# A change to a kernel

A Trainium2 kernel in Tile for eight cores. Each change is traced through the code before it is run; then its result is given, and at the end why.

## The inputs

From the reference program:

~~~python
kernel_name = 'mk_flamingo_gated_d1_seqx_r4_ab7b42'
~~~

The reference program's inputs, by name, type and shape, before any split over the cores:

~~~text
x: bfloat16 [4, 512, 1024]
ctx_4096: bfloat16 [4, 64, 1024]
mask_BxSxS2_ff0: bfloat16 [4, 512, 64]
g_xattn: bfloat16 [1]
g_ffn: bfloat16 [1]
L0_xattn_wq: bfloat16 [1024, 4096]
L0_xattn_wk: bfloat16 [1024, 1024]
L0_xattn_wv: bfloat16 [1024, 1024]
L0_xattn_wo: bfloat16 [4096, 1024]
L0_ffn_weight: bfloat16 [1024, 1024]
L0_ffn_bias: bfloat16 [1024]
L0_ffn_gate_w: bfloat16 [8, 1024]
L0_ffn_in_channel_scale: bfloat16 [8, 1024]
L0_ffn_out_channel_scale: bfloat16 [8, 1024]
~~~

## The kernel

This version passes the check below.

~~~python
import numpy as np
from concourse import mybir, bass
from concourse.libnrt import ArmIdentity
from concourse.kernels.custom_comms.operand import get_peer_info
BF = mybir.dt.bfloat16
F32 = mybir.dt.float32
AF = mybir.ActivationFunctionType
OP = mybir.AluOpType
AX = mybir.AxisListType
ET = mybir.EngineType
_B = ("core_a", "core_b")
def input_shard_spec():
    return {
        "x": (_B, None, None),
        "ctx_4096": (_B, None, None),
        "mask_BxSxS2_ff0": (_B, None, None),
        "L0_xattn_wq": (None, "hbm"),
        "L0_xattn_wk": (None, "hbm"),
        "L0_xattn_wv": (None, "hbm"),
        "L0_xattn_wo": ("hbm", None),
        "L0_ffn_weight": (("core_a", "core_b", "hbm"), None),
    }
_PA = {}
def _peer(arm, r):
    if not _PA:
        for k in range(128):
            a = ArmIdentity(k, n=128)
            _PA[a.logical] = a.pa
    return get_peer_info(arm.pa, _PA[arm.logical - arm.logical % 8 + r])
def _send(cc, arm, dst_rank, dst, src, sem):
    p = _peer(arm, dst_rank)
    cc.remote_dma(dst, src, remote_sem=sem, pid=p.peer_pid, routing_id=p.peer_routing_id, dma_engine_mask=p.peer_dma_mask)
def _incs(arm, dst_rank):
    return bin(_peer(arm, dst_rank).peer_dma_mask).count("1")
def _tables():
    inv = 1.0 / 10000.0 ** (np.arange(0, 128, 2, dtype=np.float32) / np.float32(128))
    ang = np.arange(512, dtype=np.float32)[:, None] * inv[None, :].astype(np.float32)
    return np.cos(ang), np.sin(ang)
def kernel(tc, ins, outs):
    nc = tc.nc
    out = outs[0]
    x = ins["x"][0]
    ctx = ins["ctx_4096"][0]
    mask = ins["mask_BxSxS2_ff0"][0]
    wq, wk, wv, wo = (ins["L0_xattn_" + n] for n in ("wq", "wk", "wv", "wo"))
    wf = ins["L0_ffn_weight"]
    GROUPS = [list(range(8))]
    cos, sin = _tables()
    import ml_dtypes
    bf = ml_dtypes.bfloat16
    qtab = np.stack([np.tile(cos.T, (2, 1)), np.tile(-sin.T, (2, 1)), np.tile(sin.T, (2, 1))], 1)
    qtab_d = nc.inline_tensor(np.ascontiguousarray(qtab.astype(np.float32)).astype(bf), name="qtab")
    s = np.float32(1.0 / np.sqrt(128.0))
    ktab = np.stack([cos[:64] * s, cos[:64] * s, -sin[:64] * s, sin[:64] * s], 1).astype(np.float32)
    ktab_d = nc.inline_tensor(np.ascontiguousarray(ktab), name="ktab")
    ident_d = nc.inline_tensor(np.eye(128, dtype=np.float32).astype(bf), name="identb")
    from contextlib import ExitStack
    with ExitStack() as es:
        ent = es.enter_context
        cst = ent(tc.sbuf_pool(name="cst", bufs=1))
        wrk = ent(tc.sbuf_pool(name="wrk", bufs=2))
        w4 = ent(tc.sbuf_pool(name="w4", bufs=10))
        psB = ent(tc.psum_pool(name="psB", bufs=8))
        bank = lambda shape, dt=F32: psB.tile(shape, dt, name="b", tag="b")
        T = lambda shape, name, dt=BF: cst.tile(shape, dt, name=name)
        rx = [T([128, 1024], "rx%d" % c) for c in range(2)]
        PIECES = [(c, 256 * q, 256) for c in range(2) for q in range(4)]
        gat = [T([128, 8, w], "gat%d" % i) for i, (c, lo, w) in enumerate(PIECES)]
        gall = [g[:, :, :] for g in gat]
        gslot = lambda i, r: gat[i][:, r, :]
        wT = T([128, 8, 8, 128], "wT")
        cc = ent(tc.collective(replica_groups=GROUPS, shared_outs=[rx[0][:], rx[1][:], wT[:]] + gall, sems=11))
        sem_rx, sem_gat, sem_w = cc.sems[0:2], cc.sems[2:10], cc.sems[10]
        nh = T([128, 1], "nh", F32)
        nc.vector.memset(nh[:], -0.5)
        nc.scalar.activation(wrk.tile([128, 1], F32, name="rs")[:], nh[:], AF.Exp)
        hf_a = nc.scalar.snap(nc.scalar.partition_id() % 2)
        hf_v = nc.vector.snap(nc.vector.partition_id() % 2)
        ident = T([128, 128], "ident")
        x_t = [wrk.tile([128, 1024], BF, name="xt", bufs=4) for t in range(4)]
        ctx_t = T([64, 1024], "ctx_t")
        W4 = lambda shape, name: w4.tile(shape, BF, name=name, tag="w4")
        wk_t = [W4([128, 4, 512], "wk%d" % j) for j in range(2)]
        wv_t = [W4([128, 4, 512], "wv%d" % j) for j in range(2)]
        wq_t = [W4([128, 8, 256], "wq%d" % j) for j in range(6)]
        wo_t = {}
        qtab_t = T([128, 2, 3, 256], "qtab_t")
        ktab_t = T([64, 4, 64], "ktab_t", F32)
        mask_t = T([128, 4, 64], "mask_t")
        xo_t = [T([128, 1024], "xo%d" % c) for c in range(2)]
        wf_t = T([128, 1024], "wf_t")
        gw_t = T([8, 1024], "gw_t")
        ics_t = T([40, 512], "ics_t")
        ocs_t = T([40, 512], "ocs_t")
        exd = [T([128, 2, 32], "exd%d" % c) for c in range(2)]
        bias_t = T([128, 1024], "bias_t")
        g_t = T([128, 2], "g_t")
        wq_r = wq.rearrange("(k p) n -> p k n", p=128)
        L, L2 = nc.sync.dma_start, nc.scalar.dma_start
        wk_r = wk.rearrange("(k p) n -> p k n", p=128)
        wv_r = wv.rearrange("(k p) n -> p k n", p=128)
        wo_r = wo.rearrange("(h p) n -> p h n", p=128)
        def load_wq(j):
            if j >= 6:
                wq_t.append(W4([128, 8, 256], "wq%d" % j))
            L(out=wq_t[j][:], in_=wq_r[:, :, 256 * j:256 * (j + 1)])
        def load_tab(c):
            for i in range(2):
                off = c * 256 + (hf_s * 128 if i == 0 else 128 - hf_s * 128)
                L(out=qtab_t[:, c, :, i * 128:(i + 1) * 128], in_=qtab_d[:, :, bass.ds(off, 128)])
        def load_mask():
            L(out=ktab_t[:], in_=ktab_d[:, :, :])
            for c in range(2):
                for i in range(2):
                    off = c * 256 + (hf_s * 128 if i == 0 else 128 - hf_s * 128)
                    L(out=mask_t[:, 2 * c + i, :], in_=mask[bass.ds(off, 128), :])
        def load_wo(j):
            wo_t[j] = W4([128, 2, 1024], "wo%d" % j)
            L(out=wo_t[j][:], in_=wo_r[:, 2 * j:2 * j + 2, :])
        L(out=x_t[0][:], in_=x[0:128, :])
        L2(out=x_t[1][:], in_=x[128:256, :])
        L(out=ident[:], in_=ident_d[:, :])
        load_wq(0)
        pid_s = nc.sync.partition_id()
        hf_s = nc.sync.snap(pid_s % 2)
        load_wq(1)
        L(out=x_t[2][:], in_=x[256:384, :])
        L(out=x_t[3][:], in_=x[384:512, :])
        load_tab(0)
        L(out=ctx_t[:], in_=ctx)
        load_wq(2)
        load_tab(1)
        for q in range(2):
            L(out=wk_t[q][:], in_=wk_r[:, 4 * q:4 * q + 4])
        for q in range(2):
            L(out=wv_t[q][:], in_=wv_r[:, 4 * q:4 * q + 4])
        load_wq(3)
        load_mask()
        for j in range(4, 6):
            load_wq(j)
        L2(out=g_t[:, 0:1], in_=ins["g_xattn"][None, :].to_broadcast([128, 1]))
        L2(out=g_t[:, 1:2], in_=ins["g_ffn"][None, :].to_broadcast([128, 1]))
        def load_late():
            L(out=wf_t[:], in_=wf[:, :])
            L(out=bias_t[:], in_=ins["L0_ffn_bias"][None, :].to_broadcast([128, 1024]))
            for h in range(2):
                L(out=ocs_t[32 * h:32 * h + 8, :], in_=ins["L0_ffn_out_channel_scale"][:, 512 * h:512 * h + 512])
            for j in range(6, 8):
                load_wq(j)
            for j in range(4):
                load_wo(j)
            L(out=gw_t[:], in_=ins["L0_ffn_gate_w"][:, :])
            for h in range(2):
                L(out=ics_t[32 * h:32 * h + 8, :], in_=ins["L0_ffn_in_channel_scale"][:, 512 * h:512 * h + 512])
            for c in range(2):
                L(out=xo_t[c][:], in_=x[bass.ds(c * 256 + hf_s * 128, 128), :])
        tg = T([128, 2], "tg", F32)
        def tanh_g():
            ga = T([128, 2], "ga", F32)
            gs = T([128, 2], "gs", F32)
            nc.vector.tensor_scalar(ga[:], g_t[:], -1.0, None, OP.mult)
            nc.vector.tensor_tensor(ga[:], ga[:], g_t[:], OP.max)
            nc.scalar.activation(ga[:], ga[:], AF.Exp, scale=-2.0)
            nc.vector.tensor_scalar(gs[:], g_t[:], 0.0, 2.0, OP.is_ge, OP.mult)
            nc.vector.tensor_scalar(gs[:], gs[:], -1.0, None, OP.add)
            nc.vector.tensor_scalar(tg[:], ga[:], 1.0, None, OP.add)
            nc.vector.reciprocal(tg[:], tg[:])
            nc.vector.tensor_scalar(ga[:], ga[:], -1.0, 1.0, OP.mult, OP.add)
            nc.vector.tensor_tensor(tg[:], tg[:], ga[:], OP.mult)
            nc.vector.tensor_tensor(tg[:], tg[:], gs[:], OP.mult)
        def transpose8(src, rows=128):
            hv = [bank([128, 4, rows], BF) for h in range(2)]
            for k in range(8):
                nc.tensor.transpose(hv[k // 4][:, k % 4, :], src[:, k * 128:(k + 1) * 128], ident[0:rows, 0:rows])
            return hv
        def evict8(hv, dst):
            nc.scalar.copy(dst[:, 0:4, :], hv[0][:])
            nc.vector.tensor_copy(dst[:, 4:8, :], hv[1][:])
        xnT = [[T([128, 4, 256], "xnT%d_%d" % (c, h)) for h in range(2)] for c in range(2)]
        XS = [None] * 4
        rsl = T([128, 4], "rsl", F32)
        def xmean(t):
            mv = wrk.tile([128, 4], F32, name="mv", bufs=4)
            cut = 256 if t == 1 else 512
            junk = wrk.tile([128, 1024], BF, name="junk", tag="PN", bufs=4)
            nc.scalar.activation(junk[:, cut:1024], x_t[t][:, cut:1024], AF.Copy, scale=-1.0 / 1024, accum_out=mv[:, 1:2])
            nc.vector.tensor_reduce(mv[:, 0:1], x_t[t][:, 0:cut], AX.X, OP.add)
            XS[t] = (mv,)
        def xcen(t):
            mv = XS[t][0]
            nc.vector.scalar_tensor_tensor(mv[:, 2:3], mv[:, 0:1], -1.0 / 1024, mv[:, 1:2], OP.mult, OP.add)
            xc = wrk.tile([128, 1024], BF, name="xn")
            nc.vector.tensor_scalar(xc[:], x_t[t][:], mv[:, 2:3], None, OP.add)
            XS[t] = (mv, xc)
        def xvar(t):
            mv = XS[t][0]
            junk = wrk.tile([128, 1024], BF, name="junk", tag="PN", bufs=4)
            nc.scalar.activation(junk[:], x_t[t][:], AF.Square, bias=mv[:, 2:3], accum_out=mv[:, 3:4])
        def xrs(t):
            mv = XS[t][0]
            o = 2 * (t // 2)
            nc.vector.tensor_scalar(rsl[:, bass.ds(o + hf_v if t % 2 == 0 else o + 1 - hf_v, 1)], mv[:, 3:4], 1.0 / 1024, 1e-5, OP.mult, OP.add)
        def xpow():
            nc.gpsimd.tensor_tensor(rsl[:], rsl[:], nh[:].to_broadcast([128, 4]), OP.pow)
        def xtr(t):
            XS[t] = XS[t] + (transpose8(XS[t][1]),)
        def xev(t):
            c, i = t // 2, t % 2
            off = hf_a * 128 if i == 0 else 128 - hf_a * 128
            offv = hf_v * 128 if i == 0 else 128 - hf_v * 128
            nc.scalar.copy(xnT[c][0][:, :, bass.ds(off, 128)], XS[t][2][0][:])
            nc.vector.tensor_copy(xnT[c][1][:, :, bass.ds(offv, 128)], XS[t][2][1][:])
        kblk = T([128, 4, 2, 128], "kblk")
        VT = T([128, 4, 64], "VT")
        nc.gpsimd.memset(kblk[:], 0.0)
        for c in range(2):
            nc.gpsimd.memset(exd[c][:], 0.0)
        KV = {}
        def kv_ctx():
            ps = transpose8(ctx_t, 64)
            KV["cT"] = wrk.tile([128, 8, 64], BF, name="cT", tag="t1")
            evict8(ps, KV["cT"])
        def kv_mm():
            cT = KV["cT"]
            pk, pv = bank([128, 512]), bank([128, 512])
            for k in range(8):
                nc.tensor.matmul(pk[0:64, :], cT[:, k, :], wk_t[k // 4][:, k % 4, :], start=k == 0, stop=k == 7)
                nc.tensor.matmul(pv[64:128, :], cT[:, k, :], wv_t[k // 4][:, k % 4, :], start=k == 0, stop=k == 7)
            KV["vs"] = wrk.tile([128, 512], BF, name="vs", tag="qs")
            nc.scalar.copy(KV["vs"][64:128, :], pv[64:128, :])
            k1 = wrk.tile([64, 4, 2, 64], BF, name="k1", tag="s1", bufs=4)
            k2 = wrk.tile([64, 4, 2, 64], BF, name="k2", tag="s1", bufs=4)
            KV["kd"] = kd = wrk.tile([64, 4, 2, 2, 64], BF, name="kd", tag="xs")
            kps = pk[0:64, :].rearrange("p (g h f) -> p g h f", g=4, h=2)
            for h in range(2):
                nc.vector.tensor_tensor(k1[:, :, h, :], kps[:, :, h, :], ktab_t[:, h:h + 1, :].to_broadcast([64, 4, 64]), OP.mult)
                nc.vector.tensor_tensor(k2[:, :, h, :], kps[:, :, 1 - h, :], ktab_t[:, 2 + h:3 + h, :].to_broadcast([64, 4, 64]), OP.mult)
            for d in range(2):
                nc.vector.tensor_tensor(kd[:, :, :, d, :], k1[:], k2[:], OP.add)
        def kv_tr():
            kd, vs = KV["kd"], KV["vs"]
            vt = bank([128, 4, 64], BF)
            for g in range(4):
                nc.tensor.transpose(vt[:, g, :], vs[64:128, g * 128:(g + 1) * 128], ident[64:128, 64:128])
            nc.scalar.activation(VT[:], vt[:], AF.Copy, scale=tg[:, 0:1])
            kt = bank([128, 8, 64], BF)
            for g in range(4):
                for h in range(2):
                    nc.tensor.transpose(kt[:, 2 * g + h, :], kd[:, g, h, :, :].rearrange("p d f -> p (d f)"), ident[0:64, 0:64])
            for q in range(2):
                nc.vector.tensor_copy(kblk[64 * q:64 * q + 64, :, :, 64 * q:64 * q + 64],
                                      kt[64 * q:64 * q + 64, :, :].rearrange("p (g h) f -> p g h f", g=4))
        QR = [[gat[j // 4][:, 2 * (j % 4):2 * (j % 4) + 2, :] for j in range(8)],
              [T([128, 2, 256], "QR1_%d" % j)[:] for j in range(8)]]
        QS = {}
        def qproj(c, j):
            ps = bank([128, 2, 256])
            w = wq_t[j][:].rearrange("p k (e h f) -> p k e h f", e=2, h=2)
            for h in range(2):
                for k in range(8):
                    for e in range(2):
                        nc.tensor.matmul(ps[64 * e:64 * e + 64, h, :], w[:, k, e, h, :], xnT[c][k // 4][:, k % 4, :], start=k == 0, stop=k == 7)
            qs = wrk.tile([128, 2, 256], BF, name="qs")
            nc.scalar.copy(qs[:], ps[:])
            QS[c, j] = qs
        def rope(c, j):
            qs = QS[c, j]
            t1 = wrk.tile([128, 2, 256], BF, name="t1")
            t2 = wrk.tile([128, 2, 256], BF, name="t2")
            nc.vector.tensor_tensor(t1[:], qs[:], qtab_t[:, c, 0:1, :].to_broadcast([128, 2, 256]), OP.mult)
            nc.vector.tensor_tensor(t2[:], qs[:, ::-1, :], qtab_t[:, c, 1:3, :], OP.mult)
            nc.vector.tensor_tensor(QR[c][j], t1[:], t2[:], OP.add)
        PN = [None] * 4
        SC = {}
        def smm(*units):
            pe = [bank([128, 2, 4, 64]) for e in range(2)]
            for u, (t, g) in enumerate(units):
                c, i = t // 2, t % 2
                for j in range(4):
                    for h in range(2):
                        for e in range(2):
                            r = slice(64 * e, 64 * e + 64)
                            nc.tensor.matmul(pe[e][:, u, j, :], QR[c][4 * g + j][r, h, i * 128:(i + 1) * 128], kblk[r, (4 * g + j) // 2, h, r], start=h == 0, stop=h == 1)
            for u, (t, g) in enumerate(units):
                if g == 0:
                    PN[t] = wrk.tile([128, 8, 128], BF, name="PN", bufs=4)
                p = PN[t][:, 4 * g:4 * g + 4, :].rearrange("p j (e f) -> p (j e) f", e=2)
                pv = PN[t][:, 4 * g:4 * g + 4, :].rearrange("p j (e f) -> p e j f", e=2)
                s1 = wrk.tile([128, 8, 64], F32, name="s1", bufs=4)
                for e in range(2):
                    nc.vector.scalar_tensor_tensor(s1[:, 4 * e:4 * e + 4, :], pe[e][:, u, :, :], rsl[:, t:t + 1], mask_t[:, t:t + 1, :].to_broadcast([128, 4, 64]), OP.mult, OP.add)
                SC[t, g] = dict(s1=s1, p=p, pv=pv)
        def smax(t, g, eng=nc.gpsimd):
            s1 = SC[t, g]["s1"]
            mx = wrk.tile([128, 8], F32, name="mx")
            nc.vector.tensor_reduce(mx[:], s1[:], AX.X, OP.max)
            eng.tensor_tensor(s1[:], s1[:], mx[:].unsqueeze(2).to_broadcast([128, 8, 64]), OP.subtract)
        def sexp(t, g):
            nc.scalar.activation(SC[t, g]["pv"], SC[t, g]["s1"][:].rearrange("p (e j) f -> p e j f", e=2), AF.Exp)
        def ssum(t, g):
            sm = wrk.tile([128, 8], F32, name="sm")
            nc.vector.tensor_reduce(sm[:], SC[t, g]["p"], AX.X, OP.add)
            rc = wrk.tile([128, 8], F32, name="rc", bufs=4)
            nc.vector.reciprocal(rc[:], sm[:])
            SC[t, g]["rc"] = rc
        def snrm(t, g, eng):
            p = SC[t, g]["p"]
            eng.tensor_tensor(p, p, SC[t, g]["rc"][:].unsqueeze(2).to_broadcast([128, 8, 64]), OP.mult)
        VW = T([128, 8, 1024], "VW")
        VWs = T([128, 2, 8], "VWs", F32)
        VWm = T([128, 8], "VWm")
        def vw(j):
            for n in range(2):
                ps = bank([128, 512])
                for e in range(2):
                    nc.tensor.matmul(ps[64 * e:64 * e + 64, :], VT[:, j // 2, :], wo_t[j][:, e, n * 512:(n + 1) * 512], start=True, stop=True)
                nc.scalar.activation(VW[:, j, n * 512:(n + 1) * 512], ps[:], AF.Copy, accum_out=VWs[:, n, j:j + 1])
        def vw_mean():
            nc.vector.tensor_tensor(VWm[:], VWs[:, 0, :], VWs[:, 1, :], OP.add)
        PT = [None] * 4
        def ptrans(t, both=True):
            hv = transpose8(PN[t][:].rearrange("p j f -> p (j f)"))
            PT[t] = wrk.tile([128, 8, 128], BF, name="PT")
            if both:
                evict8(hv, PT[t])
            else:
                for h in range(2):
                    nc.scalar.copy(PT[t][:, 4 * h:4 * h + 4, :], hv[h][:])
        sendb = [None, None]
        x1 = [T([128, 1024], "x1_%d" % c, F32) for c in range(2)]
        def other_mm(c, n, js=range(8), ps=None):
            t = 2 * c + 1
            if 0 in js:
                ps = bank([128, 512])
            for j in js:
                nc.tensor.matmul(ps[:], PT[t][:, j, :], VW[:, j, n * 512:(n + 1) * 512], start=j == 0, stop=j == 7)
            if 7 in js:
                if n == 0:
                    sendb[c] = wrk.tile([128, 1024], BF, name="sendb", tag="xt", bufs=4)
                nc.scalar.copy(sendb[c][:, n * 512:(n + 1) * 512], ps[:])
            return ps
        def other_send(c):
            for arm in tc.SwitchCoreId([ET.Pool], n=128):
                r = arm.logical % 8
                _send(cc, arm, r ^ 1, rx[c][:], sendb[c][:], sem_rx[c])
            cc.wait_inc(sem_rx[c], 16, acquire=[rx[c][:]])
        OW = [None, None]
        def own_mm(c, n, js=range(8), q=0, w=512):
            sl = slice(n * 512 + q * w, n * 512 + q * w + w)
            if 0 in js:
                OW[c] = (OW[c] or []) + [bank([128, 512])]
            ps = OW[c][-1]
            for j in js:
                nc.tensor.matmul(ps[:, 0:w], PT[2 * c][:, j, :], VW[:, j, sl], start=j == 0, stop=j == 7)
        FST = [None, None]
        OST = [None, None]
        MS = [None, None]
        def own_mean(c):
            MS[c] = bank([128, 512])
            for j in range(8):
                nc.tensor.matmul(MS[c][:, 0:1], PT[2 * c][:, j, :], VWm[:, j:j + 1], start=j == 0, stop=j == 7)
        def own_r(c):
            OST[c] = wrk.tile([128, 8], F32, name="ost")
            nc.vector.scalar_tensor_tensor(x1[c][:], xo_t[c][:], 1.0, rx[c][:], OP.mult, OP.add, accum_out=OST[c][:, 0:1])
            nc.vector.tensor_scalar(OST[c][:, 1:2], OST[c][:, 0:1], MS[c][:, 0:1], -1.0 / 1024, OP.add, OP.mult)
        def own_add(c, n, q=0, w=512):
            st = OST[c]
            if n == 0:
                FST[c] = [wrk.tile([128, 1024], BF, name="xn"), wrk.tile([128, 1], F32, name="rs")]
            xc = FST[c][0]
            sl = slice(n * 512 + q * w, n * 512 + (q + 1) * w)
            nc.vector.scalar_tensor_tensor(xc[:, sl], OW[c][n + q][:, 0:w], st[:, 1:2], x1[c][:, sl], OP.add, OP.add)
            junk = wrk.tile([128, 512], BF, name="junkh", tag="t2")
            nc.scalar.activation(junk[:, 0:w], xc[:, sl], AF.Square, scale=1.0 / 32, accum_out=st[:, 2 + n + q:3 + n + q])
        def own_eps(c):
            nc.vector.tensor_scalar(OST[c][:, 2:3], OST[c][:, 2:3], 1e-5, None, OP.add)
        def own_rs(c, parts=1):
            st, rs = OST[c], FST[c][1]
            if parts == 1:
                nc.vector.tensor_scalar(rs[:], st[:, 2:3], st[:, 3:4], 1e-5, OP.add, OP.add)
            else:
                nc.vector.tensor_scalar(rs[:], st[:, 4:5], st[:, 3:4], st[:, 2:3], OP.add, OP.add)
            nc.gpsimd.tensor_tensor(rs[:], rs[:], nh[:], OP.pow)
        def own_bias(c, h):
            sl = slice(512 * h, 512 * h + 512)
            nc.gpsimd.tensor_tensor(x1[c][:, sl], FST[c][0][:, sl], bias_t[:, sl], OP.add)
        def ffn_sign():
            nc.scalar.activation(wf_t[:], wf_t[:], AF.Sign)
        def ffn_weights():
            wm = wrk.tile([128, 8, 128], BF, name="wm", tag="osb", bufs=1)
            evict8(transpose8(wf_t), wm)
            inc = cc.remote_dma_broadcast_einops(wT[:].rearrange("p r k o -> p r (k o)"), wm[:].rearrange("p k o -> p (k o)"), remote_sem=sem_w, repeat="R p f -> S p R f")
            cc.wait_inc(sem_w, inc, acquire=[wT[:]])
        gwT = T([128, 8, 8], "gwT")
        def ffn_small():
            evict8(transpose8(gw_t, 8), gwT)
        def ffn_scales():
            for h in range(2):
                o = ocs_t[32 * h:32 * h + 8, :]
                nc.gpsimd.tensor_scalar(o, o, tg[32 * h:32 * h + 8, 1:2], None, OP.mult)
            nc.scalar.activation(bias_t[:], bias_t[:], AF.Copy, scale=tg[:, 1:2])
        fin = [None, None]
        FS = [{}, {}]
        def prep1(c, h, ks=range(4)):
            xc = FST[c][0]
            if h == 0:
                FS[c] = dict(xfT=wrk.tile([128, 8, 128], BF, name="xfT"))
            if 0 in ks:
                FS[c]["hv"] = bank([128, 4, 128], BF)
            hv = FS[c]["hv"]
            for k in ks:
                nc.tensor.transpose(hv[:, k, :], xc[:, (4 * h + k) * 128:(4 * h + k + 1) * 128], ident[:])
            if 3 not in ks:
                return
            if h == 0:
                nc.scalar.copy(FS[c]["xfT"][:, 0:4, :], hv[:])
            else:
                nc.vector.tensor_copy(FS[c]["xfT"][:, 4:8, :], hv[:])
        def prep2(c):
            xfT = FS[c]["xfT"]
            FS[c]["lg"] = lg = bank([128, 512])
            for k in range(8):
                nc.tensor.matmul(lg[:, 0:8], xfT[:, k, :], gwT[:, k, :], start=k == 0, stop=k == 7)
        def route(c):
            lg, rs = FS[c]["lg"], FST[c][1]
            nm = wrk.tile([128, 1], F32, name="nm")
            nc.vector.tensor_reduce(nm[:], lg[:, 0:8], AX.X, OP.max)
            dl = wrk.tile([128, 8], F32, name="dl")
            nc.vector.tensor_scalar(dl[:], lg[:, 0:8], nm[:, 0:1], None, OP.subtract)
            ex = exd[c]
            nc.scalar.activation(ex[:, :, 0:8], dl[:].unsqueeze(1).to_broadcast([128, 2, 8]), AF.Exp, scale=rs[:, 0:1])
            FS[c]["rt"] = (ex, wrk.tile([128, 1], F32, name="es_"))
        def route2(c, step=None):
            (ex, es_), rs = FS[c]["rt"], FST[c][1]
            if step in (None, 0):
                nc.vector.tensor_reduce(es_[:], ex[:, 0, 0:8], AX.X, OP.add)
                nc.vector.reciprocal(es_[:], es_[:])
            if step in (None, 1):
                FS[c]["wt"] = wt = wrk.tile([128, 1], F32, name="wt")
                nc.vector.tensor_scalar(wt[:], es_[:], es_[:, 0:1], rs[:, 0:1], OP.mult, OP.mult)
        def prep3(c):
            rT = wrk.tile([40, 128], BF, name="rT")
            pr = bank([128, 128], BF)
            nc.tensor.transpose(pr[0:40, :], FS[c]["rt"][0][:].rearrange("p a b -> p (a b)")[:, 0:40], ident[:])
            nc.vector.tensor_copy(rT[:], pr[0:40, :])
            FS[c]["rT"] = rT
        def prep4(c):
            xfT, rT = FS[c]["xfT"], FS[c]["rT"]
            xs = wrk.tile([128, 8, 128], BF, name="xs")
            FS[c].update(xs=xs, x1b=x1[c])
            pi = [bank([128, 4, 128]) for h in range(2)]
            for k in range(4):
                for h in range(2):
                    nc.tensor.matmul(pi[h][:, k, :], ics_t[32 * h:32 * h + 8, k * 128:(k + 1) * 128], rT[32 * h:32 * h + 8, :], start=True, stop=True)
            for h, lo, w in ((0, 0, 2), (0, 2, 2), (1, 0, 4)):
                nc.vector.tensor_tensor(xs[:, 4 * h + lo:4 * h + lo + w, :], pi[h][:, lo:lo + w, :], xfT[:, 4 * h + lo:4 * h + lo + w, :], OP.mult)
        def prep5(c):
            rT = FS[c]["rT"]
            osb = wrk.tile([128, 1024], BF, name="osb", bufs=1) if c == 0 else wf_t
            po = [bank([128, 512]) for n in range(2)]
            for n in range(2):
                nc.tensor.matmul(po[n][:], rT[32 * n:32 * n + 8, :], ocs_t[32 * n:32 * n + 8, :], start=True, stop=True)
            for n in range(2):
                nc.scalar.copy(osb[:, n * 512:(n + 1) * 512], po[n][:])
            FS[c].update(osb=osb)
        def ffn_mm(i, ks=range(8)):
            c, lo, w = PIECES[i]
            xs = FS[c]["xs"]
            if 0 in ks:
                FS[c][i] = bank([128, 512])
            pf = FS[c][i]
            for k in ks:
                nc.tensor.matmul(pf[:, 0:w].rearrange("p (r o) -> p r o", o=128), xs[:, k, :], wT[:, lo // 128:(lo + w) // 128, k, :], start=k == 0, stop=k == 7)
        def ffn_fin(i):
            c, lo, w = PIECES[i]
            osb, x1b, pf, wt = FS[c]["osb"], FS[c]["x1b"], FS[c][i], FS[c]["wt"]
            sl = slice(lo, lo + w)
            if lo == 0:
                fin[c] = wrk.tile([128, 1024], BF, name="fin", tag="xt", bufs=4)
            t = wrk.tile([128, 512], F32, name="ft", tag="s1", bufs=4)
            nc.vector.scalar_tensor_tensor(t[:, 0:w], pf[:, 0:w], wt[:, 0:1], osb[:, sl], OP.mult, OP.mult)
            FS[c][i] = t
        def ffn_fin2(i):
            c, lo, w = PIECES[i]
            sl = slice(lo, lo + w)
            nc.vector.scalar_tensor_tensor(fin[c][:, sl], FS[c][i][:, 0:w], OST[c][:, 1:2], FS[c]["x1b"][:, sl], OP.subtract, OP.add)
        def ffn_finp(i):
            c, lo, w = PIECES[i]
            osb, x1b, pf, wt = FS[c]["osb"], FS[c]["x1b"], FS[c][i], FS[c]["wt"]
            sl = slice(lo, lo + w)
            t = wrk.tile([128, 512], F32, name="ft", tag="s1", bufs=4)
            nc.scalar.activation(t[:, 0:w], pf[:, 0:w], AF.Copy, scale=wt[:, 0:1])
            nc.gpsimd.tensor_tensor(t[:, 0:w], t[:, 0:w], osb[:, sl], OP.mult)
            nc.gpsimd.tensor_tensor(fin[c][:, sl], t[:, 0:w], x1b[:, sl], OP.add)
        def gsend(ii):
            for arm in tc.SwitchCoreId([ET.Pool], n=128):
                r = arm.logical % 8
                for i in ii:
                    c, lo, w = PIECES[i]
                    if r:
                        _send(cc, arm, 0, gslot(i, r), fin[c][:, lo:lo + w], sem_gat[i])
                    else:
                        inc = sum(_incs_from(arm, q) for q in range(1, 8))
                        cc.wait_inc(sem_gat[i], inc, acquire=[gall[i]])
        def _incs_from(arm, q):
            base = arm.logical - arm.logical % 8
            return bin(get_peer_info(_PA[base + q], _PA[base]).peer_dma_mask).count("1")
        out_r = out.rearrange("b (c h p) d -> c p b h d", c=2, h=2)
        def own_store(i):
            c, lo, w = PIECES[i]
            sl = slice(lo, lo + w)
            nc.sync.dma_start(out=out_r[c][:, 0, 0, sl], in_=fin[c][:, sl])
        def gat_store(i):
            c, lo, w = PIECES[i]
            sl = slice(lo, lo + w)
            for h, b0 in ((1, 0), (0, 1)):
                nc.sync.dma_start(out=out_r[c][:, b0:4, h, sl], in_=gat[i][:, 2 * b0 + h:8:2, :])
        def store_all():
            with tc.If(pid_s == 0):
                for i in range(8):
                    if i < 4:
                        own_store(i)
                    if 3 <= i < 7:
                        own_store(i + 1)
                    gat_store(i)
        with tc.manual_schedule(engines={ET.PE, ET.DVE, ET.Activation, ET.Pool}):
            wz = T([128, 512], "wz")
            WM = [None]
            nc.vector.memset(wz[:], 0.0)
            def warmup(n):
                WM[0] = bank([128, 512])
                for k in range(n):
                    nc.tensor.matmul(WM[0][:], wz[:, 0:128], wz[:], start=True, stop=True)
            nc.vector.memset(rsl[:, bass.ds(hf_v, 1)], 0.0)
            warmup(8)
            xmean(0)
            xmean(1)
            xcen(0)
            xtr(0)
            xcen(1)
            xev(0)
            xtr(1)
            xev(1)
            warmup(3)
            xmean(2)
            xmean(3)
            xcen(2)
            xcen(3)
            qproj(0, 0)
            xvar(0)
            rope(0, 0)
            qproj(0, 1)
            xtr(2)
            xtr(3)
            xev(2)
            xev(3)
            xvar(1)
            rope(0, 1)
            xvar(2)
            xvar(3)
            kv_ctx()
            qproj(0, 2)
            qproj(1, 0)
            rope(0, 2)
            rope(1, 0)
            qproj(1, 1)
            tanh_g()
            rope(1, 1)
            for t in range(4):
                xrs(t)
            xpow()
            kv_mm()
            load_late()
            qproj(1, 2)
            rope(1, 2)
            qproj(0, 3)
            load_wo(4)
            kv_tr()
            rope(0, 3)
            qproj(0, 4)
            ffn_sign()
            ffn_scales()
            qproj(0, 5)
            rope(0, 4)
            smm((1, 0), (0, 0))
            smax(1, 0)
            rope(0, 5)
            sexp(1, 0)
            smax(0, 0)
            qproj(0, 6)
            vw(0)
            rope(0, 6)
            sexp(0, 0)
            ssum(1, 0)
            snrm(1, 0, nc.gpsimd)
            qproj(0, 7)
            vw(1)
            rope(0, 7)
            ssum(0, 0)
            snrm(0, 0, nc.gpsimd)
            qproj(1, 3)
            load_wo(5)
            vw(2)
            rope(1, 3)
            vw(3)
            smm((1, 1), (0, 1))
            smax(1, 1)
            qproj(1, 4)
            load_wo(6)
            sexp(1, 1)
            rope(1, 4)
            ssum(1, 1)
            snrm(1, 1, nc.gpsimd)
            smax(0, 1)
            qproj(1, 5)
            load_wo(7)
            vw(4)
            vw(5)
            sexp(0, 1)
            smm((3, 0), (2, 0))
            rope(1, 5)
            ssum(0, 1)
            snrm(0, 1, nc.gpsimd)
            ffn_weights()
            ffn_small()
            smax(3, 0)
            qproj(1, 6)
            vw(6)
            ptrans(1, False)
            sexp(3, 0)
            rope(1, 6)
            smax(2, 0)
            vw(7)
            qproj(1, 7)
            ssum(3, 0)
            snrm(3, 0, nc.gpsimd)
            sexp(2, 0)
            ptrans(0, False)
            rope(1, 7)
            ssum(2, 0)
            snrm(2, 0, nc.gpsimd)
            vw_mean()
            other_mm(0, 0)
            smm((3, 1),)
            smax(3, 1, nc.vector)
            sexp(3, 1)
            other_mm(0, 1)
            other_send(0)
            smm((2, 1),)
            ssum(3, 1)
            snrm(3, 1, nc.vector)
            smax(2, 1, nc.vector)
            sexp(2, 1)
            own_mean(0)
            own_mm(0, 0)
            own_mm(0, 1, range(0, 4))
            ptrans(3, False)
            own_mm(0, 1, range(4, 8))
            own_r(0)
            ssum(2, 1)
            snrm(2, 1, nc.gpsimd)
            own_add(0, 0)
            own_add(0, 1)
            own_rs(0)
            own_bias(0, 0)
            own_bias(0, 1)
            nc.gpsimd.tensor_scalar(x1[0][:, 768:1024], x1[0][:, 768:1024], OST[0][:, 1:2], None, OP.subtract)
            other_mm(1, 0)
            prep1(0, 0)
            prep1(0, 1)
            ptrans(2)
            OM = other_mm(1, 1, range(0, 4))
            prep2(0)
            route(0)
            other_mm(1, 1, range(4, 8), OM)
            other_send(1)
            route2(0)
            own_mean(1)
            own_mm(1, 0, range(0, 4))
            prep3(0)
            own_mm(1, 0, range(4, 6))
            prep4(0)
            prep5(0)
            own_mm(1, 0, range(6, 8))
            ffn_mm(0, range(0, 4))
            own_r(1)
            own_add(1, 0)
            own_bias(1, 0)
            own_mm(1, 1, q=0, w=256)
            ffn_mm(0, range(4, 8))
            ffn_fin(0)
            own_mm(1, 1, q=1, w=256)
            prep1(1, 0)
            own_add(1, 1, 0, 256)
            prep1(1, 1, range(0, 2))
            ffn_mm(1, range(0, 4))
            own_eps(1)
            own_add(1, 1, 1, 256)
            ffn_fin2(0)
            gsend([0])
            prep1(1, 1, range(2, 4))
            ffn_mm(1, range(4, 8))
            own_rs(1, 2)
            ffn_fin(1)
            own_bias(1, 1)
            prep2(1)
            ffn_mm(2)
            ffn_mm(3, range(0, 2))
            route(1)
            ffn_fin2(1)
            route2(1, 0)
            prep3(1)
            route2(1, 1)
            ffn_mm(3, range(2, 6))
            ffn_fin(2)
            ffn_fin2(2)
            gsend([1, 2])
            prep4(1)
            ffn_mm(3, range(6, 8))
            ffn_finp(3)
            prep5(1)
            for i in range(4, 8):
                ffn_mm(i)
                ffn_fin(i)
                ffn_fin2(i)
            gsend([3, 4, 5, 6, 7])
            store_all()
~~~

## The check

Each version is built for the chip and then run in the instruction-level simulator with its race detector on. The run must end, and the outputs must be finite and agree with the reference within bounds. A version can fail by a data race, a semaphore race, a deadlock, NaN or inf, wrong values, a read of memory that it has not written, or a refusal by the build. The simulator fills memory that was never written with NaN and refuses most reads of bytes that still belong to an earlier tile. Tile gives a tile its slot at its first write; tiles of one tag take their slots in the order in which the code first writes them, while other ready work may be reordered; a deadlock over slots is found when the kernel is built.

## Change 1, to the kernel above

~~~diff
--- before.py
+++ after.py
@@ -63,7 +63,7 @@
         psB = ent(tc.psum_pool(name="psB", bufs=8))
         bank = lambda shape, dt=F32: psB.tile(shape, dt, name="b", tag="b")
         T = lambda shape, name, dt=BF: cst.tile(shape, dt, name=name)
-        rx = [T([128, 1024], "rx%d" % c) for c in range(2)]
+        rx = [T([128, 1028], "rx%d" % c) for c in range(2)]
         PIECES = [(c, 256 * q, 256) for c in range(2) for q in range(4)]
         gat = [T([128, 8, w], "gat%d" % i) for i, (c, lo, w) in enumerate(PIECES)]
         gall = [g[:, :, :] for g in gat]
@@ -87,7 +87,7 @@
         qtab_t = T([128, 2, 3, 256], "qtab_t")
         ktab_t = T([64, 4, 64], "ktab_t", F32)
         mask_t = T([128, 4, 64], "mask_t")
-        xo_t = [T([128, 1024], "xo%d" % c) for c in range(2)]
+        xo_t = [T([128, 1028], "xo%d" % c) for c in range(2)]
         wf_t = T([128, 1024], "wf_t")
         gw_t = T([8, 1024], "gw_t")
         ics_t = T([40, 512], "ics_t")
@@ -153,7 +153,7 @@
             for h in range(2):
                 L(out=ics_t[32 * h:32 * h + 8, :], in_=ins["L0_ffn_in_channel_scale"][:, 512 * h:512 * h + 512])
             for c in range(2):
-                L(out=xo_t[c][:], in_=x[bass.ds(c * 256 + hf_s * 128, 128), :])
+                L(out=xo_t[c][:, 0:1024], in_=x[bass.ds(c * 256 + 128 - hf_s * 128, 128), :])
         tg = T([128, 2], "tg", F32)
         def tanh_g():
             ga = T([128, 2], "ga", F32)
@@ -326,7 +326,6 @@
             else:
                 for h in range(2):
                     nc.scalar.copy(PT[t][:, 4 * h:4 * h + 4, :], hv[h][:])
-        sendb = [None, None]
         x1 = [T([128, 1024], "x1_%d" % c, F32) for c in range(2)]
         def other_mm(c, n, js=range(8), ps=None):
             t = 2 * c + 1
@@ -335,14 +334,13 @@
             for j in js:
                 nc.tensor.matmul(ps[:], PT[t][:, j, :], VW[:, j, n * 512:(n + 1) * 512], start=j == 0, stop=j == 7)
             if 7 in js:
-                if n == 0:
-                    sendb[c] = wrk.tile([128, 1024], BF, name="sendb", tag="xt", bufs=4)
-                nc.scalar.copy(sendb[c][:, n * 512:(n + 1) * 512], ps[:])
+                sl = slice(n * 512, (n + 1) * 512)
+                nc.vector.scalar_tensor_tensor(xo_t[c][:, sl], ps[:], 1.0, xo_t[c][:, sl], OP.mult, OP.add, accum_out=xo_t[c][:, 1024:1028].bitcast(F32)[:, n:n + 1])
             return ps
         def other_send(c):
             for arm in tc.SwitchCoreId([ET.Pool], n=128):
                 r = arm.logical % 8
-                _send(cc, arm, r ^ 1, rx[c][:], sendb[c][:], sem_rx[c])
+                _send(cc, arm, r ^ 1, rx[c][:], xo_t[c][:], sem_rx[c])
             cc.wait_inc(sem_rx[c], 16, acquire=[rx[c][:]])
         OW = [None, None]
         def own_mm(c, n, js=range(8), q=0, w=512):
@@ -361,15 +359,16 @@
                 nc.tensor.matmul(MS[c][:, 0:1], PT[2 * c][:, j, :], VWm[:, j:j + 1], start=j == 0, stop=j == 7)
         def own_r(c):
             OST[c] = wrk.tile([128, 8], F32, name="ost")
-            nc.vector.scalar_tensor_tensor(x1[c][:], xo_t[c][:], 1.0, rx[c][:], OP.mult, OP.add, accum_out=OST[c][:, 0:1])
-            nc.vector.tensor_scalar(OST[c][:, 1:2], OST[c][:, 0:1], MS[c][:, 0:1], -1.0 / 1024, OP.add, OP.mult)
+            rs = rx[c][:, 1024:1028].bitcast(F32)
+            nc.vector.tensor_scalar(OST[c][:, 0:1], rs[:, 0:1], rs[:, 1:2], MS[c][:, 0:1], OP.add, OP.add)
+            nc.vector.tensor_scalar(OST[c][:, 1:2], OST[c][:, 0:1], -1.0 / 1024, None, OP.mult)
         def own_add(c, n, q=0, w=512):
             st = OST[c]
             if n == 0:
                 FST[c] = [wrk.tile([128, 1024], BF, name="xn"), wrk.tile([128, 1], F32, name="rs")]
             xc = FST[c][0]
             sl = slice(n * 512 + q * w, n * 512 + (q + 1) * w)
-            nc.vector.scalar_tensor_tensor(xc[:, sl], OW[c][n + q][:, 0:w], st[:, 1:2], x1[c][:, sl], OP.add, OP.add)
+            nc.vector.scalar_tensor_tensor(xc[:, sl], OW[c][n + q][:, 0:w], st[:, 1:2], rx[c][:, sl], OP.add, OP.add)
             junk = wrk.tile([128, 512], BF, name="junkh", tag="t2")
             nc.scalar.activation(junk[:, 0:w], xc[:, sl], AF.Square, scale=1.0 / 32, accum_out=st[:, 2 + n + q:3 + n + q])
         def own_eps(c):
@@ -692,8 +691,8 @@
             own_mm(1, 1, q=1, w=256)
             prep1(1, 0)
             own_add(1, 1, 0, 256)
+            ffn_mm(1, range(0, 4))
             prep1(1, 1, range(0, 2))
-            ffn_mm(1, range(0, 4))
             own_eps(1)
             own_add(1, 1, 1, 256)
             ffn_fin2(0)
@@ -711,12 +710,12 @@
             route2(1, 0)
             prep3(1)
             route2(1, 1)
-            ffn_mm(3, range(2, 6))
+            ffn_mm(3, range(2, 5))
             ffn_fin(2)
             ffn_fin2(2)
             gsend([1, 2])
             prep4(1)
-            ffn_mm(3, range(6, 8))
+            ffn_mm(3, range(5, 8))
             ffn_finp(3)
             prep5(1)
             for i in range(4, 8):
~~~

### Trace

1. Hunks in order.
   - `rx` widens from 1024 to 1028 bf16 columns. It is a remote landing buffer listed in `shared_outs`.
   - `xo_t` widens the same way.
   - The `xo_t` load fills columns 0:1024 from row `c*256 + 128 - hf_s*128` instead of `c*256 + hf_s*128`.
   - `sendb` (tag "xt") disappears. `other_mm` now evicts its bank on VectorE, adding into `xo_t` and placing a row sum in columns 1024:1028 viewed as F32.
   - `other_send` ships `xo_t[c]`, signalling `sem_rx[c]`.
   - `own_r` no longer writes `x1`. It adds two received sums and `MS[c]`.
   - `own_add` reads `rx` in place of `x1`.
   - `ffn_mm(1, range(0, 4))` moves ahead of `prep1(1, 1, range(0, 2))`, and piece 3 is split 2/3/3 instead of 2/4/2.

2. Which rows does the new load fetch? In `xev`, tile i=0 goes to column `hf_a * 128` and i=1 to `128 - hf_a * 128`. With hf=0, slot 0 holds rows 0:128 and slot 1 rows 128:256; with hf=1 they swap. `other_mm` uses `PT[2c+1]`, which is slot 1, so its rows start at `c*256 + 128 - hf*128`. The load uses exactly that start: 128 for hf=0 and 0 for hf=1. The send goes to `r ^ 1`, whose own slot 0 starts at `(1-hf)*128`, the same row. The residual therefore lands on the right rows.

3. Is the residual counted once? The receiver gets `rx = x + peer partial`. `own_add` forms `OW + st[:, 1:2] + rx`, which is own partial, minus mean, plus x plus peer partial. The old form put x + rx in `x1` and then added the same terms. The algebra agrees.

4. The mean. `accum_out` for n=0 and n=1 gives the sums of `x + partial` over the two halves. `own_r` computes `rs0 + rs1 + MS`, where `MS` is the row sum of the own partial through `VWm`, then multiplies by -1/1024. This is the former value. The received data has one additional bf16 rounding, while the sum is taken from the fp32 accumulator. `xc` is itself bf16, so the added error is of the size already present.

5. Bytes of the tail. Columns 1024:1028 start at byte 2048 and run to 2056, which is two fp32 words at a 4-byte boundary. A row is 2056 bytes, so the F32 view steps 514 words per partition. n=0 writes word 0 and n=1 writes word 1, both before `other_send(c)` in code. The load writes columns 0:1024. The send of `xo_t[c][:]` thus reads 1028 written columns.

6. Operand legality. The eviction has one PSUM tensor, `ps`, and one SBUF tensor, `xo_t`; output and accumulator are in SBUF. The Trainium skill's PSUM page allows a VectorE instruction one PSUM tensor input, and this uses one. Output equals in1 at the same addresses. A PSUM input excludes the two-port mode, so halves are not processed out of step. In `own_r`, both pointer scalars are F32 and so have the same dtype, as the skill's scalar-operand rule requires. One is in SBUF and one in PSUM; pointers do not count toward the PSUM limit. The accumulator output is F32, as in the other `accum_out` uses.

7. Could the tail raise a non-finite value? Words viewed as bf16 in the remote copy include low halves of fp32 sums, and some patterns will be NaN-shaped. The transfer has one dtype on both sides, so the bits are moved, not computed on, and `rs` reads them back as F32. No arithmetic takes columns 1024:1028 as bf16: `own_add` slices stop at 1024. A checker scanning copied bf16 values would object. The printed lines show no such scan, so this remains the residual risk.

8. Ordering of `rx`. `cc.wait_inc(sem_rx[c], 16, acquire=[rx[c][:]])` covers the full 1028 columns. `own_r` and `own_add` follow it and read the acquired tile. The count comes from the engine mask, not the width, so 16 still means all landed. Nothing writes `xo_t[c]` after the send, so the outgoing read has no later writer.

9. Is `x1` read before a write? `own_bias(0, 0)` and `own_bias(0, 1)` fill columns 0:1024 before the `x1[0][:, 768:1024]` subtraction and before `ffn_fin2(0)`. For c=1, `own_bias(1, 0)` and `own_bias(1, 1)` both precede `ffn_fin2(4)`. The inputs are `FST` and `bias_t`, not old `x1`.

10. Tag "xt" has 4 slots: four `x_t`, then `fin[0]` and `fin[1]`. Two fewer tiles now pass through, and the `x_t` readers end at `xvar`. No slot wait arises there.

11. Is the xo load early enough? It sits at the end of `load_late`, behind `wo3` in the code. The six w4 slots before it come free from `kv_mm` and early `qproj` calls, all ahead of `other_mm(0, 0)` and none needing `xo_t`. There is no cycle.

12. PSUM tag "b", 8 slots, counted from `own_mean(1)` as 1: OW1_0=2, pr=3, pi=4–5, po=6–7, pf0=8, OW1_1=9, OW1_2=10, hv=11, pf1=12, hv=13, lg=14, pf2=15, pf3=16. Slot 9 can reuse pr, read in `prep3(0)` earlier and released before MS1. For slots 12 and 13, pr, both pi, MS1 and OW1_0 have all been read by then, in `prep3(0)`, `prep4(0)`, `own_r(1)` and `own_add(1, 0)`. Slot 16 reuses pf0, read by `ffn_fin(0)`. The swap exchanges two tiles whose predecessors are both already finished with.

13. Accumulation groups. Piece 3 runs k = 0–1, 2–4, 5–7, with start at 0 and stop at 7, each once, before `ffn_finp(3)`. Piece 1 has its own bank while `prep1` transposes use another, so no bits of its group are cleared.

14. Space. The large tiles total about 117,400 (cst), 40,960 (w4) and 49,664 (wrk) bytes, plus about 992 in small tiles at 32 each, near 209,050. The four widened tiles add at most 128, giving about 209,200 against about 212,800. It fits.

15. Weighing: no ordering, slot, legality or algebra fault was found. The riskiest new access is the F32 view in the tail of a bf16 tile carried over the remote copy. It closes on the two `accum_out` writes before the send and on the full-width `acquire=[rx[c][:]]`. The forecast is a pass, with the NaN-shaped halves of step 7 as the main doubt.

Verdict before the run: it passes the check (chance of passing: 75 in 100).

### Result

The version produced NaN or inf.

~~~text
concourse.bass_interp.WorkerFailure: Worker process crashed during simulation: 6 (exit code 1), 7 (exit code 1)
Worker 6 raised bass_rust.NonfiniteError: xo0_147 has 1 nan elements, 0.0007599708171206226%
(The other workers' errors are in this exception's `raised`, and on stderr.)
~~~

## Trying a fix

Step 7 left this as its main doubt. `xo0_147` is `xo_t[0]`: one NaN in 128 * 1028 elements is 0.00076%. On worker 6 the low half of an fp32 sum in columns 1024:1028 is likely NaN-shaped when the send reads bf16.

~~~diff
--- before.py
+++ after.py
@@ -328,4 +328,5 @@
                     nc.scalar.copy(PT[t][:, 4 * h:4 * h + 4, :], hv[h][:])
         x1 = [T([128, 1024], "x1_%d" % c, F32) for c in range(2)]
+        xsum = [T([128, 2], "xsum%d" % c, F32) for c in range(2)]
         def other_mm(c, n, js=range(8), ps=None):
             t = 2 * c + 1
@@ -336,5 +337,8 @@
             if 7 in js:
                 sl = slice(n * 512, (n + 1) * 512)
-                nc.vector.scalar_tensor_tensor(xo_t[c][:, sl], ps[:], 1.0, xo_t[c][:, sl], OP.mult, OP.add, accum_out=xo_t[c][:, 1024:1028].bitcast(F32)[:, n:n + 1])
+                nc.vector.scalar_tensor_tensor(xo_t[c][:, sl], ps[:], 1.0, xo_t[c][:, sl], OP.mult, OP.add, accum_out=xsum[c][:, n:n + 1])
+                hi = xo_t[c][:, 1024 + 2 * n:1025 + 2 * n]
+                nc.vector.tensor_copy(hi, xsum[c][:, n:n + 1])
+                nc.vector.tensor_tensor(xo_t[c][:, 1025 + 2 * n:1026 + 2 * n], xsum[c][:, n:n + 1], hi, OP.subtract)
             return ps
         def other_send(c):
@@ -360,7 +364,6 @@
         def own_r(c):
             OST[c] = wrk.tile([128, 8], F32, name="ost")
-            rs = rx[c][:, 1024:1028].bitcast(F32)
-            nc.vector.tensor_scalar(OST[c][:, 0:1], rs[:, 0:1], rs[:, 1:2], MS[c][:, 0:1], OP.add, OP.add)
-            nc.vector.tensor_scalar(OST[c][:, 1:2], OST[c][:, 0:1], -1.0 / 1024, None, OP.mult)
+            nc.vector.tensor_reduce(OST[c][:, 0:1], rx[c][:, 1024:1028], AX.X, OP.add)
+            nc.vector.tensor_scalar(OST[c][:, 1:2], OST[c][:, 0:1], MS[c][:, 0:1], -1.0 / 1024, OP.add, OP.mult)
         def own_add(c, n, q=0, w=512):
             st = OST[c]
~~~

Each fp32 row sum now travels as a bf16 value plus its bf16 remainder, both finite, and all four tail columns are written before the send. The receiver adds them in fp32, losing only bits beyond about sixteen. Two small tiles cost at most 64 bytes against roughly 3,600 free. No bank or semaphore count changes. The remaining risk is a second fault further on that the early stop hid. Chance of passing: 88 in 100.

The patched version passed the check.

The patched version passed; it was not run on a chip. The run bears out that the packed tail was what stopped the check; which instruction scanned it remains a guess. The patch cures this: no fp32 word lies in a bf16 tile, for both `c` and both `n`. It gives up the exact fp32 sums and adds two VectorE instructions per eviction and two small tiles. The two reorderings stay, and no run tested them alone.

## Why change 1 failed

The percentage in the message fits a count over the 128 * 1028 bf16 elements of `xo_t[0]`. So the tile was judged in bf16, the dtype of the view `xo_t[c][:]` through which the send reads it without a bitcast, although the bits of its tail were written through an F32 view. Before the change `sendb[c]` held only bf16 values, and the fp32 row sum went through `accum_out` into `OST[c]`, an F32 tile that was never sent.

Only the simulator's check objects to these bits. On a chip the row sums would arrive intact: source and destination share one dtype, so the DMA copies bits, and `own_r` reads the tail back as F32.

The trace in hindsight. Step 7 went wrong in its weighing. It found the very bits, then closed with "The printed lines show no such scan". It relied on no bf16 arithmetic touching the tail, and took the absence of a printed scan as a reason to rate a scan of the copied tile as only a residual risk. Step 15 then says that the F32 view closes on the two writes and the acquire, which settle its order but not how its bits read as bf16. The check's own text lists "NaN or inf" as a failure of its own, besides its demand that the outputs be finite, and `_send(cc, arm, r ^ 1, rx[c][:], xo_t[c][:], sem_rx[c])` passes the tail in the default dtype of `T`, `BF`.

Step 7 also never counted. A bf16 word is NaN for 254 of 65,536 patterns, and a tile has 256 low halves, so about one NaN per tile is expected if those bits are spread evenly. Eight cores with two tiles each make a clean run very unlikely. A suspicion that strong was left as a "main doubt" at 75.

Step 5 is right that the tail is written and aligned, but written does not mean finite in the dtype of the view through which the send reads it. Steps 2 and 3 hold on recount. Step 4 has the right mean but miscounts a rounding: the old `sendb` was bf16 too, so the sent data is still rounded once, now after `x` is added instead of before.

To carry over. When a change packs fp32 words into a bf16 tile through a bitcast, ask in which dtype the whole tile is later passed and how many low halves can read as NaN or infinity. Sending each sum as a bf16 value and its bf16 remainder keeps every element finite when the data is, at the price of the sum's last bits.
